# A change to a kernel

A Trainium2 kernel in raw Bass. Each change is traced through the code before it is run; then its result is given, and at the end why.

## The inputs

From the reference program:

~~~python
kernel_name = 'mk_vit_tower_d2_tok_img1024_r4_1f72a9'
~~~

The reference program's inputs, by name, type and shape:

~~~text
x: float32 [64, 3, 168, 168]
L0_tok_pixel_masks: float32 [4, 1, 168, 168]
L0_tok_conv_w: float32 [256, 3, 14, 14]
L0_tok_class_emb: float32 [256]
L0_tok_la_ln_q_g: float32 [256]
L0_tok_la_ln_q_b: float32 [256]
L0_tok_la_wq: float32 [256, 256]
L0_tok_la_ln_kv_g: float32 [256]
L0_tok_la_ln_kv_b: float32 [256]
L0_tok_la_wkv: float32 [256, 512]
L0_tok_la_proj_w: float32 [256, 256]
L0_tok_la_proj_b: float32 [256]
L0_tok_ga_ln_q_g: float32 [256]
L0_tok_ga_ln_q_b: float32 [256]
L0_tok_ga_wq: float32 [256, 256]
L0_tok_ga_ln_kv_g: float32 [256]
L0_tok_ga_ln_kv_b: float32 [256]
L0_tok_ga_wkv: float32 [256, 512]
L0_tok_ga_proj_w: float32 [256, 256]
L0_tok_ga_proj_b: float32 [256]
L0_tok_mod_w: float32 [256, 256]
L0_tok_mod_b: float32 [256]
L0_attn_W_Iq: float32 [128, 256]
L0_attn_W_Ik: float32 [128, 256]
L0_attn_W_Iw: float32 [4, 256]
L0_attn_gate_bias: float32 [4]
L0_attn_head_importance_bias: float32 [16]
L0_attn_W_q: float32 [256, 256]
L0_attn_W_k: float32 [256, 256]
L0_attn_W_v: float32 [256, 256]
L0_attn_W_gv: float32 [256, 256]
L0_attn_W_go: float32 [256, 256]
L0_attn_W_o: float32 [256, 256]
L0_ffn_g1: float32 [256]
L0_ffn_g2: float32 [256]
L0_ffn_Wq: float32 [256, 256]
L0_ffn_Wkc: float32 [64, 256]
L0_ffn_Wvc: float32 [64, 256]
L0_ffn_Wo: float32 [256, 256]
L0_ffn_Wr: float32 [8, 256]
L0_ffn_expert_bias: float32 [8]
L0_ffn_sW1: float32 [256, 256]
L0_ffn_sW2: float32 [256, 256]
L0_ffn_sW3: float32 [256, 256]
L0_ffn_eW1: float32 [8, 256, 256]
L0_ffn_eW2: float32 [8, 256, 256]
L0_ffn_eW3: float32 [8, 256, 256]
L1_attn_W_Q: float32 [8, 256, 32]
L1_attn_W_K: float32 [8, 256, 32]
L1_attn_W_V: float32 [8, 256, 32]
L1_attn_W_G: float32 [256, 256]
L1_attn_W_O: float32 [256, 256]
L1_attn_gn_weight: float32 [256]
L1_attn_gn_bias: float32 [256]
L1_ffn_W1: float32 [1024, 256]
L1_ffn_b1: float32 [1024]
L1_ffn_W2: float32 [256, 1024]
L1_ffn_b2: float32 [256]
~~~

## The kernel

This version passes the check below. Parts that the changes do not touch are left out, as marked.

~~~python
from contextlib import ExitStack
import numpy as np
import concourse.bass as bass
from concourse import mybir
F32 = mybir.dt.float32
ALU = mybir.AluOpType
ACT = mybir.ActivationFunctionType
AX = mybir.AxisListType
P = 128
B = 64
HB = B // 2
T = 17
# ... lines 13 to 16 left out
NJ = 9
ITERS = 8
XC = NJ * P
# ... lines 20 to 22 left out
NT = B * T
NH = HB * T
NWH = HB * HW
CH = NH // 2
LC = NWH // 2
QC = C // 4
FIXED = T * 256 + T * T * 4 + NJ * C + 2 * T * 16
# ... lines 30 to 33 left out
EPS_LN = 1e-5
# ... lines 35 to 49 left out
def build(nc, a, out):
    ctx = ExitStack()
    with ctx:
# ... lines 53 to 55 left out
        def sem(name):
            if name not in sems:
                sems[name] = ctx.enter_context(nc.semaphore(name))
            return sems[name]
        ps = ctx.enter_context(nc.psum_tensor("ps", [P, 8, 512], F32))
        hT, xT, yT, oT = (sb(n, [P, 2, NT]) for n in ("hT", "xT", "yT", "oT"))
# ... lines 62 to 90 left out
        prodW = take(NJ * C)
# ... lines 92 to 100 left out
        kv_flat = take(NJ * 2 * KVS)
        kv_raw = kv_flat.rearrange("p (j s n) -> p j s n", j=NJ, s=2)
# ... lines 103 to 114 left out
        sc = take(NJ * 8)
# ... lines 116 to 168 left out
        NORMS = [("lnga", 0), ("ln0", 0), ("lnga", 1), ("ln0", 1), ("ln1", 0), ("rms1", 0), ("rms2", 0),
                 ("ln2", 0), ("ln1", 1), ("rms1", 1), ("rms2", 1), ("ln2", 1), ("ln3", 0), ("ln3", 1)]
        NORM_BANKS = {"lnga": X4, "ln0": X4, "ln1": Y4, "rms1": Y4, "rms2": Y4, "ln2": X4, "ln3": X4}
# ... lines 172 to 179 left out
        def _(sp):
# ... lines 181 to 206 left out
            for g in range(XRING, ITERS * NCG):
                sp.wait_ge(sem("conv_evac"), 2 * (g - XRING) + 2)
                load_x(g)
            sp.wait_ge(sem("win_done"), ITERS)
# ... lines 211 to 226 left out
            for s in range(2):
                for c in range(2):
                    sp.wait_ge(sem("final"), 4 * s + 2 * c + 2)
                    load(out[:, :, cols(s, c)], hT[:, :, cols(s, c)], "out_done")
            sp.wait_ge(sem("out_done"), 64)
        @block.tensor
        def _(pe):
# ... lines 234 to 255 left out
            def conv(i, beside=None):
                for g in range(2 * NCG):
                    c, m = g // 2, g % 2
                    r = (NCG * i + c) % XRING
                    if m == 0:
                        pe.wait_ge(sem(f"x_in{r}"), 32 * ((NCG * i + c) // XRING + 1))
                    after(pe, "conv_evac", 6 * i + g - 1)
                    for kk in range(4):
                        mm(ps[:, g % 2, 0:CONV_N], w_conv[:, kk, m * P:(m + 1) * P],
                           x_main[r][:, kk, :], start=(kk == 0), stop=False)
                    mm(ps[:, g % 2, 0:CONV_N], w_convr[0:K_REST, m * P:(m + 1) * P],
                       x_rest[r][0:K_REST, :], start=False, stop=True).then_inc(sem("conv_ready"), 1)
                    if beside and g in beside:
                        beside[g]()
            def window_kv(i, drained=()):
                waits(drained)
                for j in range(NJ):
                    if j % 3 == 0:
                        pe.wait_ge(sem("conv_evac"), 6 * i + 2 * (j // 3) + 2)
                    b = 2 + 2 * (j % 2)
                    after(pe, "kv_evac", 9 * i + j - 1)
                    for s in range(2):
                        for kk in range(2):
                            last = mm(ps[:, b + s, 0:KVN], patch_emb[:, kk, j * P:(j + 1) * P],
                                      w_kvc[:, kk, s, 0:KVN], start=(kk == 0), stop=(kk == 1))
                    last.then_inc(sem("kv_ready"), 1)
                pe.wait_ge(sem("sums_ready"), i + 1)
                after(pe, "win_done", i - 1)
                st = ps[:, 6 + i % 2, :]
                for j in range(NJ):
                    mm(st[:, 300 + j:301 + j], sq_sum[:, j * P:(j + 1) * P], avg[:, 0:1], start=True, stop=True)
                mm(st[:, 309:310], rsq_sum, avg[:, 0:1], start=True, stop=True)
                for kk in range(2):
# ... lines 289 to 295 stand in the diff
                        for m in range(2):
                            last = nc.tensor.transpose(ps[:, X4[g], (2 * i + m) * P:(2 * i + m + 1) * P],
                                                       aggW[:, 2 * g + i, m * P:(m + 1) * P], ident[:, :])
                    last.then_inc(sem("aggT_ready"), 1)
            def linear(name, s, w, src, n, banks, src_ready, drained=(), used=None):
                waits(drained)
                for c in range(2):
                    waits(src_ready(c))
                    for m in range(2):
                        for k in range(2):
                            last = mm(ps[:, banks[2 * c + m], 0:n], w[:, k, m * P:(m + 1) * P],
                                      src[:, k, cols(s, c, n)], start=(k == 0), stop=(k == 1))
                        last.then_inc(sem(name + "_ready"), 1)
            def norm_stats(name, s, src, n, src_ready, drained=()):
                banks = NORM_BANKS[name]
                waits(drained)
                for c in range(2):
                    waits(src_ready(c))
                    if not name.startswith("rms"):
                        for k in range(2):
                            mm(ps[:, banks[2 * c], 0:n], avg[:, :], src[:, k, cols(s, c, n)],
                               start=(k == 0), stop=(k == 1))
                    after(pe, *norm(name, s, "sq", c + 1))
                    for k in range(2):
                        last = mm(ps[:, banks[2 * c + 1], 0:n], avg[:, :], sqb[:, spot(name, s, c) % 2, k, 0:n],
                                  start=(k == 0), stop=(k == 1))
                    last.then_inc(sem("norm_stat"), 1)
            def to_images(name, s, w, src, n, nt, banks, src_ready, drained=()):
                groups = (nt + 1) // 2
                waits(drained)
# ... lines 326 to 333 left out
                                          src[:, k, s * NH + t * HB:s * NH + (t + 1) * HB], w[:, k, q, :],
                                          start=(k == 0), stop=(k == 1), skip_group_check=True)
                    last.then_inc(sem(name + "_ready"), 1)
            spread = ident[:, :].rearrange("p (m r b) -> p r m b", m=2, r=2)
            def to_channels(name, s, src, nt, banks, ready, drained=()):
                waits(drained)
                pe.wait_ge(sem(ready), s + 1)
                for g in range((nt + 7) // 8):
                    for t in range(8 * g, min(8 * g + 8, nt)):
                        for r in range(2):
                            last = mm(ps[64 * r:64 * r + 64, banks[g], (t % 8) * QC:(t % 8 + 1) * QC]
                                      .rearrange("p (m b) -> p m b", m=2),
                                      src[:, t, 0:QC], spread[:, r], start=True, stop=True, skip_group_check=True)
                    last.then_inc(sem(name + "_ready"), 1)
            def token_ready(name, s, n=CH):
                return lambda t: [norm(name, s, "out", min(2, ((t + 1) * HB - 1) // n + 1))]
            def local_output(s):
                agg_transposes(s)
                linear("proj", s, w_proj, xT, LC, X4, lambda c: [("aggT_used", 2 * s + c + 1)],
                       [("w_tok_in", 80), ("aggT_used", 2 * s + 2)])
            def patch_output(s):
# ... lines 355 to 361 stand in the diff
                    last = mm(ps[:, 2, 0:2], avg[:, :], small[:, 2 * k:2 * k + 2], start=(k == 0), stop=(k == 1))
                last.then_inc(sem("cls_stat"), 1)
            def class_query():
                pe.wait_ge(sem("cls_bcast"), 1)
                pe.wait_ge(sem("w_tok_in"), 80)
                for q in range(4):
                    for k in range(2):
                        last = mm(ps[32 * q:32 * q + 32, 3, 0:QC], small[:, 16 + 64 * k:16 + 64 * k + 32],
                                  w_gq[:, k, q, :], start=(k == 0), stop=(k == 1))
                last.then_inc(sem("gq_ready"), 1)
            def global_kv(s):
                to_images("gkv", s, w_gkv, xT, 128, HW, X4, lambda t: [("lnga_aff", 2 * s + t // 8 + 1)],
                          [norm("lnga", s, "out", 2)])
            def class_output(s):
                to_channels("gagg", s, small[:, 272:336].unsqueeze(1), 1, X4, "gatt_done", [("gkv_used", 8 * s + 8), ("kv_evac", NJ * 6)])
                pe.wait_ge(sem("gagg_used"), s + 1)
                for m in range(2):
                    for k in range(2):
                        last = mm(ps[:, 3 + m, 0:HB], w_gproj[:, k, m * P:(m + 1) * P],
                                  oT[:, k, s * NH:s * NH + HB], start=(k == 0), stop=(k == 1))
                    last.then_inc(sem("gproj_ready"), 1)
            def ln0_stats(s):
                norm_stats("ln0", s, hT, CH, lambda c: [], [("h_tok", 4 * s + 4), ("h_cls", 2 * s + 2)])
            def att0_qkv(s):
                to_images("qkv0", s, w_qkvg, xT, 256, T, X4, token_ready("ln0", s),
                          [("w_attn_in", 48), norm("ln0", s, "out", 2)])
            def att0_gate(s):
                linear("go", s, w_go, xT, CH, X4, lambda c: [], [("qkv0_used", 9 * s + 9)])
            def of_tokens(ap, i):
                return ap.rearrange("p (t b) -> p b t", b=HB)[:, i, :]
            def att0_channels(s):
                to_channels("att0", s, qkv(s, 256), T, Y4, "att0_done", [("win_done", ITERS), ("moe_used", 4 * s)])
            def att0_output(s):
                linear("wo", s, w_o, oT, CH, Y4, lambda c: [("att0_gated", 2 * s + c + 1)], [("att0_used", 3 * s + 3)])
                norm_stats("ln1", s, hT, CH, lambda c: [("wo_used", 4 * s + 2 * c + 2)], [("wo_used", 4 * s + 4)])
            def mqa_scores(s):
                t_ = mqa_of[s]
                linear("mq", s, w_mq, yT, CH, Y4, lambda c: [norm("rms1", s, "out", c + 1)],
                       [norm("ln1", s, "out", 2), ("w_ffn_in", 48)])
                pe.wait_ge(sem("mq_used"), 4 * s + 3)
                for c in range(2):
                    for k in range(2):
                        last = mm(ps[:, Y4[c], 0:CH], w_mk[:, k, :], yT[:, k, cols(s, c)],
                                  start=(k == 0), stop=(k == 1))
                    last.then_inc(sem("mk_ready"), 1)
                for g in range(8):
                    for k in range(2):
                        for j in range(4):
                            last = mm(ps[32 * j:32 * j + T, Y4[2], g * QC:(g + 1) * QC],
                                      of_tokens(yT[:, k, s * NH:(s + 1) * NH], 4 * g + j), w_mv[:, k, :],
# ... lines 412 to 443 left out
            def att1_output(s):
                linear("mo", s, w_mo, oT, CH, Y4, lambda c: [("att1_used", 4 * s + 4)])
                norm_stats("rms2", s, xT, CH, lambda c: [("mo_used", 4 * s + 2 * c + 2)], [("mo_used", 4 * s + 4)])
            def router(s):
                after(pe, *norm("rms2", s, "out", 2))
                for t in range(5):
                    n = min(P, NH - t * P)
                    for k in range(2):
                        c0 = s * NH + t * P
                        last = mm(ps[0:n, Y4[0], t * NEXP:(t + 1) * NEXP], yT[:, k, c0:c0 + n], w_r[:, k, :],
# ... lines 454 to 467 left out
            def experts(s, c, drained=()):
                base = 36 * s + 18 * c
                waits(drained)
                after(pe, "moe_used", 4 * s + 2 * c)
                for n in range(18 + 2):
                    if n < 18:
# ... lines 474 to 476 left out
                        for w in range(2):
                            for k in range(2):
                                last = mm(ps[:, 2 + 2 * (n % 2) + w, 0:CH], w_exp[:, e, w, k, m * P:(m + 1) * P],
                                          yT[:, k, cols(s, c)], start=(k == 0), stop=(k == 1))
# ... lines 481 to 492 left out
            def retention_stats(s):
                norm_stats("ln2", s, hT, CH, lambda c: [("moe_used", 4 * s + 2 * c + 2)])
            def retention_qkv(s):
                to_images("qkv2", s, w_l1qkv, xT, 192, T, X4, token_ready("ln2", s),
                          [("w_l1_in", 128), norm("ln2", s, "out", 2)])
            def retention_gate(s):
                linear("g", s, w_l1g, xT, CH, X4, lambda c: [], [("qkv2_used", 9 * s + 9)])
# ... lines 500 to 505 left out
                linear("l1o", s, w_l1o, oT, CH, Y4, lambda c: [("att2_gated", 2 * s + c + 1)],
                       [("att2_used", 3 * s + 3), ("gam_used", 1)])
            def mlp(s):
                pe.wait_ge(sem("tern_done"), 1)
                norm_stats("ln3", s, hT, CH, lambda c: [("l1o_used", 4 * s + 2 * c + 2)],
                           [("qkv2_used", 18), ("g_used", 8), ("l1o_used", 4 * s + 4)])
                after(pe, *norm("ln3", s, "out", 2))
                for c in range(2):
                    k0 = 2 * s + c
                    for f in range(8):
                        after(pe, "hid_done", 8 * k0 + f - 3)
                        for k in range(2):
                            last = mm(ps[:, Y4[f % 4], 0:CH], w_t1[:, k, f * P:(f + 1) * P],
                                      xT[:, k, cols(s, c)], start=(k == 0), stop=(k == 1))
                        last.then_inc(sem("fc1_ready"), 1)
                    pe.wait_ge(sem("hid_done"), 8 * k0 + 8)
                    for m in range(2):
                        for f in range(8):
                            last = mm(ps[:, X4[2 * c + m], 0:CH], w_t2[:, f, m * P:(m + 1) * P],
                                      hid[:, c, f, :], start=(f == 0), stop=(f == 7))
                        last.then_inc(sem("fc2_ready"), 1)
            pe.wait_ge(sem("w_conv_in"), 32)
# ... lines 528 to 541 stand in the diff
            window_kv(7)
            local_output(1)
            patch_output(1)
            lnga_stats(1)
            global_kv(1)
            att0_channels(0)
            class_output(1)
            ln0_stats(1)
            att0_output(0)
            att0_qkv(1)
            mqa_scores(0)
            att0_gate(1)
            mqa_weigh(0)
            att1_output(0)
            router(0)
            combine(0)
            experts(0, 0)
            experts(0, 1)
            att0_channels(1)
            retention_stats(0)
            att0_output(1)
            retention_qkv(0)
# ... lines 564 to 570 left out
            experts(1, 1)
            att2_channels(0)
            retention_stats(1)
            att2_output(0)
            retention_qkv(1)
            retention_gate(1)
            mlp(0)
            att2_channels(1)
            att2_output(1)
            mlp(1)
        @block.scalar
        def _(act):
            A = nc.scalar.activation
            def waits(pairs):
                for s, value in pairs:
                    after(act, s, value)
            def window_rstd(i):
                act.wait_ge(sem("var10"), i + 1)
                A(st10, st10, ACT.Ln).then_inc(sem("ln10"), 1)
                act.wait_ge(sem("ln10"), i + 1)
                A(st10, st10, ACT.Exp, scale=-0.5).then_inc(sem("rstd10"), 1)
# ... lines 592 to 598 stand in the diff
                    act.wait_ge(sem("conv_ready"), 6 * i + g + 1)
                    if g == 0:
# ... lines 601 to 612 stand in the diff
                    act.wait_ge(sem("kv_ready"), 9 * i + j + 1)
                    b = 2 + 2 * (j % 2)
                    A(kv_raw[:, j, :, 0:KVN], ps[:, b:b + 2, 0:KVN], ACT.Copy).then_inc(sem("kv_evac"), 1)
                    if beside and j in beside:
                        beside[j]()
            def norm_act(name, s, src, n, src_ready, drained=()):
                banks = NORM_BANKS[name]
                waits(drained)
                for c in range(2) if name != "rms1" else ():
                    waits(src_ready(c))
                    after(act, "norm_stat", norm(name, s, "stat", c + 1)[1] - 2)
                    A(sqb[:, spot(name, s, c) % 2, :, 0:n], src[:, :, cols(s, c, n)],
                      ACT.Square).then_inc(sem("norm_sq"), 1)
                if not name.startswith("rms"):
                    for c in range(2):
                        after(act, *norm(name, s, "stat", c + 1))
                        after(act, "norm_out", spot(name, s, c) - 1)
                        A(lnv[:, spot(name, s, c) % 2, 0:n], ps[:, banks[2 * c], 0:n],
                          ACT.Square).then_inc(sem("norm_mu2"), 1)
                for c in range(2):
                    r = lnv[:, spot(name, s, c) % 2, 0:n]
# ... lines 634 to 646 left out
                    else:
                        last = A(to, src, ACT.Copy)
                    last.then_inc(sem(name + "_used"), 1)
            def channels_evac(name, s, banks):
                for g in range(3):
                    n = min(8, T - 8 * g)
                    act.wait_ge(sem(name + "_ready"), 3 * s + g + 1)
                    c0 = s * NH + 8 * g * HB
                    A(oT[:, :, c0:c0 + n * HB].rearrange("p m (t b) -> p m t b", t=n),
                      ps[:, banks[g], 0:n * QC].rearrange("p (t m b) -> p m t b", t=n, m=2),
                      ACT.Copy).then_inc(sem(name + "_used"), 1)
            def local_output(s):
                for g in range(2):
                    act.wait_ge(sem("aggT_ready"), 2 * s + g + 1)
                    c0 = s * NH + 2 * g * P
                    A(xT[:, :, c0:c0 + 2 * P].rearrange("p m (i n) -> p m i n", i=2),
                      ps[:, X4[g], :].rearrange("p (i m n) -> p m i n", i=2, m=2),
                      ACT.Copy).then_inc(sem("aggT_used"), 1)
            def patch_output(s):
                for c in range(2):
                    for m in range(2):
# ... lines 668 to 673 stand in the diff
                    for m in range(2):
                        y = xT[:, m, cols(s, c, LC)]
                        last = A(y, y, ACT.Identity, bias=v("ga_ln_kv_b", m), scale=v("ga_ln_kv_g", m))
                    last.then_inc(sem("lnga_aff"), 1)
            def class_norm():
                act.wait_ge(sem("cls_var"), 1)
                A(small[:, 8:9], small[:, 8:9], ACT.Ln).then_inc(sem("cls_ln"), 1)
                act.wait_ge(sem("cls_ln"), 1)
                A(small[:, 8:9], small[:, 8:9], ACT.Exp, scale=-0.5).then_inc(sem("cls_rstd"), 1)
            def global_kv(s):
                if s == 1:
                    act.wait_ge(sem("win_done"), ITERS)
                images_evac("gkv", s, qkv(s, 128), 128, HW, X4)
            def ga_exp(s):
                act.wait_ge(sem("gsc_max"), s + 1)
                A(gs, gs, ACT.Exp, scale=C ** -0.5).then_inc(sem("gsc_exp"), 1)
            def class_output(s):
                act.wait_ge(sem("gagg_ready"), s + 1)
                A(oT[:, :, s * NH:s * NH + HB], ps[:, 2, 0:QC].rearrange("p (m b) -> p m b", m=2),
                  ACT.Copy).then_inc(sem("gagg_used"), 1)
            def ln0(s):
                norm_act("ln0", s, hT, CH, lambda c: [("h_tok", 4 * s + 4), ("h_cls", 2 * s + 2)])
            def att0_qkv(s):
                act.wait_ge(sem("gatt_done"), s + 1)
                images_evac("qkv0", s, qkv(s, 256), 256, T, X4, gate=True)
            def att0_gate(s):
                for c in range(2):
                    for m in range(2):
                        act.wait_ge(sem("go_ready"), 4 * s + 2 * c + m + 1)
                        A(yT[:, m, cols(s, c)], ps[:, X4[2 * c + m], 0:CH], ACT.Sigmoid).then_inc(sem("go_used"), 1)
# ... lines 704 to 708 left out
            def att0_output(s):
                norm_act("ln1", s, hT, CH, lambda c: [("wo_used", 4 * s + 2 * c + 2)])
                norm_act("rms1", s, xT, CH, lambda c: [])
# ... lines 712 to 723 left out
            def mqa_exp(s):
                t_ = mqa_of[s]
                act.wait_ge(sem("att1_max"), s + 1)
                A(t_.p3[:, :, 0:T], t_.p3[:, :, 0:T], ACT.Exp, scale=QC ** -0.5).then_inc(sem("att1_exp"), 1)
# ... lines 728 to 739 left out
            def att1_output(s):
                norm_act("rms2", s, xT, CH, lambda c: [("mo_used", 4 * s + 2 * c + 2)])
# ... lines 742 to 758 left out
            def retention_stats(s):
                norm_act("ln2", s, hT, CH, lambda c: [("moe_used", 4 * s + 2 * c + 2)])
            def retention_qkv(s):
                images_evac("qkv2", s, qkv(s, 192), 192, T, X4)
            def retention_gate(s):
                for c in range(2):
                    for m in range(2):
                        act.wait_ge(sem("g_ready"), 4 * s + 2 * c + m + 1)
                        A(yT[:, m, cols(s, c)], ps[:, X4[2 * c + m], 0:CH], ACT.Silu).then_inc(sem("g_used"), 1)
            def group_norm(s):
                act.wait_ge(sem("gn_var"), s + 1)
                A(S[:, 0:34], S[:, 0:34], ACT.Ln).then_inc(sem("gn_ln"), 1)
                act.wait_ge(sem("gn_ln"), s + 1)
                A(S[:, 0:34], S[:, 0:34], ACT.Exp, scale=-0.5).then_inc(sem("gn_rstd"), 1)
            def mlp(s):
                norm_act("ln3", s, hT, CH, lambda c: [("l1o_used", 4 * s + 2 * c + 2)])
                for c in range(2):
                    k0 = 2 * s + c
                    for f in range(8):
                        act.wait_ge(sem("fc1_ready"), 8 * k0 + f + 1)
                        if f == 0:
                            after(act, "fc2_ready", 2 * k0 - 2)
                        A(hid[:, c, f, :], ps[:, Y4[f % 4], 0:CH], ACT.Relu,
                          bias=v("b1", f)).then_inc(sem("hid_done"), 1)
            def ln_exp_table():
                nc.scalar.preload_act_table_set("natural_log_exp_and_others")
            ln_exp_table()
# ... lines 786 to 799 stand in the diff
            conv_evac(7)
            kv_evac(7)
            att_exp("att0", 0, 4, 16 ** -0.5)
            window_rstd(7)
# ... lines 804 to 809 stand in the diff
            class_output(1)
            ln0(1)
# ... lines 812 to 820 stand in the diff
            combine(0)
            experts(0, 0, 8, lambda: att_exp("att0", 1, 4, 16 ** -0.5))
            experts(0, 1)
            ln_exp_table()
            att0_channels(1)
            retention_stats(0)
            att0_output(1)
            retention_qkv(0)
            mqa_scores(1)
            mqa_exp(1)
            mqa_weigh(1)
            retention_gate(0)
            ln_exp_table()
            att1_output(1)
            router(1)
            combine(1)
            experts(1, 0)
            experts(1, 1, 7, lambda: group_norm(0))
            ln_exp_table()
            channels_evac("att2", 0, Y4)
            retention_stats(1)
            retention_qkv(1)
            retention_gate(1)
            ln_exp_table()
# ... lines 845 to 849 left out
        def _(dve):
# ... lines 851 to 889 left out
            sc3 = sc.rearrange("p (j h) -> p j h", j=NJ)
            def window_sums(i):
                s, r = i // 4, i % 4
                dve.wait_ge(sem("conv_evac"), 6 * i + 6)
                after(dve, "stat_ready", i)
                link(V.tensor_reduce(red_sq, patch_emb.rearrange("p m (j n) -> p m n j", j=NJ), AX.X, ALU.add))
                link(V.tensor_scalar(red, red_sq, 1.0 / NJ, None, ALU.mult))
                V.tensor_copy(yT[:, :, s * NH + r * P:s * NH + (r + 1) * P], red)
# ... lines 898 to 900 left out
            def window_scores(i):
                dve.wait_ge(sem("stat_ready"), i + 1)
                dve.wait_ge(sem("kv_evac"), 9 * i + 9)
                st = ps[:, 6 + i % 2, :]
                V.tensor_copy(mean10[:, 0:NJ], kv_raw[:, :, 0, C])
                link(V.tensor_copy(mean10[:, NJ:NJ + 1], st[:, C:C + 1]))
                link(V.tensor_tensor(mean10, mean10, mean10, ALU.mult))
                link(V.tensor_tensor(st10, st[:, 300:310], mean10, ALU.subtract))
                V.tensor_scalar(st10, st10, 0.0, EPS_LN, ALU.max, ALU.add).then_inc(sem("var10"), 1)
                dve.wait_ge(sem("rstd10"), i + 1)
                link(V.scalar_tensor_tensor(out=q_win, in0=st[:, 0:C], scalar=st10[:, NJ:NJ + 1],
                                            in1=bias_row[:, 2 * C:3 * C], op0=ALU.mult, op1=ALU.add))
                prod3 = prodW.rearrange("p (j n) -> p j n", j=NJ)
                V.tensor_tensor(qk_tmp, q_win, bias_row[:, 0:C], ALU.mult)
                link(V.tensor_tensor(prod3, kv_raw[:, :, 0, 0:C],
                                     q_win.unsqueeze(1).to_broadcast([P, NJ, C]), ALU.mult))
                V.tensor_reduce(qb8, qk_tmp.rearrange("p (h d) -> p h d", h=8), AX.X, ALU.add)
                link(V.tensor_reduce(sc, prodW.rearrange("p (a d) -> p a d", d=32), AX.X, ALU.add))
                r9 = st10[:, 0:NJ].unsqueeze(2).to_broadcast([P, NJ, 8])
                link(V.tensor_tensor(sc3, sc3, r9, ALU.mult))
                link(V.tensor_tensor(sc3, sc3, qb8.unsqueeze(1).to_broadcast([P, NJ, 8]), ALU.add))
                link(V.tensor_reduce(sm8, sc.rearrange("p (j h) -> p h j", j=NJ), AX.X, ALU.max))
                V.tensor_tensor(sc3, sc3, sm8.unsqueeze(1).to_broadcast([P, NJ, 8]),
                                ALU.subtract).then_inc(sem("sc_max"), 1)
# ... lines 925 to 931 stand in the diff
                link(V.tensor_tensor(sc3, sc3, qb8.unsqueeze(1).to_broadcast([P, NJ, 8]), ALU.mult))
                link(V.tensor_tensor(sc3, sc3, r9, ALU.mult))
                link(V.tensor_tensor(prodW.rearrange("p (j h d) -> p j h d", j=NJ, h=8),
                                     kv_raw[:, :, 1, 0:C].rearrange("p j (h d) -> p j h d", h=8),
                                     sc3.unsqueeze(3).to_broadcast([P, NJ, 8, 32]), ALU.mult))
                link(V.tensor_reduce(qk_tmp, prodW.rearrange("p (j n) -> p n j", j=NJ), AX.X, ALU.add))
                V.tensor_tensor(aggW[:, i % 4, :], qk_tmp, bias_row[:, C:2 * C], ALU.add).then_inc(sem("win_done"), 1)
                dve.wait_ge(sem("win_done"), i + 1)
            def norm_dve(name, s, src, dst, n, eps, gain=None, drained=()):
                banks = NORM_BANKS[name]
                centred = not name.startswith("rms")
                waits(drained)
                x = []
                for c in range(2):
                    r = lnv[:, spot(name, s, c) % 2, 0:n]
                    cc = cols(s, c, n)
                    if name != "rms1":
                        after(dve, *norm(name, s, "stat", c + 1))
                    if name == "rms1":
                        after(dve, "norm_out", spot(name, s, c) - 1)
                        link(V.tensor_tensor(r, r, r, ALU.mult))
                        link(V.tensor_tensor(r, r, sqb[:, c, 0, 0:n], ALU.mult))
                        V.tensor_scalar(r, r, eps, None, ALU.add).then_inc(sem("norm_var"), 1)
                    elif centred:
                        after(dve, *norm(name, s, "mu2", c + 1))
                        link(V.tensor_tensor(r, ps[:, banks[2 * c + 1], 0:n], r, ALU.subtract))
                        if name == "ln1":
                            V.tensor_scalar(sqb[:, c, 0, 0:n], r, 0.0, None, ALU.max)
                        V.tensor_scalar(r, r, 0.0, eps, ALU.max, ALU.add).then_inc(sem("norm_var"), 1)
                        x.append(mark(V.tensor_tensor(
                            dst[:, :, cc], src[:, :, cc],
                            ps[:, banks[2 * c], 0:n].unsqueeze(1).to_broadcast([P, 2, n]), ALU.subtract)))
                    else:
                        after(dve, "norm_out", spot(name, s, c) - 1)
                        V.tensor_scalar(r, ps[:, banks[2 * c + 1], 0:n], eps, None,
                                        ALU.add).then_inc(sem("norm_var"), 1)
                for c in range(2):
                    r = lnv[:, spot(name, s, c) % 2, 0:n]
                    cc = cols(s, c, n)
                    after(dve, *norm(name, s, "rstd", c + 1))
                    if centred:
                        need(x[c])
                        last = V.tensor_tensor(dst[:, :, cc], dst[:, :, cc],
                                               r.unsqueeze(1).to_broadcast([P, 2, n]), ALU.mult)
                    else:
                        for m in range(2):
                            last = V.scalar_tensor_tensor(out=dst[:, m, cc], in0=src[:, m, cc], scalar=v(gain, m),
                                                          in1=r, op0=ALU.mult, op1=ALU.mult)
                    last.then_inc(sem("norm_out"), 1)
            gq = small[:, 144:144 + QC]
            def class_query():
# ... lines 983 to 991 left out
                V.tensor_scalar(small[:, 8:9], small[:, 8:9], 0.0, EPS_LN, ALU.max, ALU.add).then_inc(sem("cls_var"), 1)
# ... lines 993 to 1008 left out
            def local_out(s):
                for c in range(2):
                    for m in range(2):
                        dve.wait_ge(sem("proj_ready"), 4 * s + 2 * c + m + 1)
                        y = yT[:, m, cols(s, c, LC)]
                        V.scalar_tensor_tensor(out=y, in0=ps[:, X4[2 * c + m], 0:LC], scalar=v("la_proj_b", m),
                                               in1=y, op0=ALU.add, op1=ALU.add).then_inc(sem("local_out"), 1)
# ... lines 1016 to 1036 left out
            def class_token(s):
                for m in range(2):
                    dve.wait_ge(sem("gproj_ready"), 2 * s + m + 1)
                    V.tensor_scalar(hT[:, m, s * NH + NWH:(s + 1) * NH], ps[:, 3 + m, 0:HB], small[:, 4 + m:5 + m],
                                    None, ALU.add).then_inc(sem("h_cls"), 1)
# ... lines 1042 to 1155 left out
            def att0_gated(s):
                for c in range(2):
                    dve.wait_ge(sem("att0_used"), 3 * s + min(3, ((c + 1) * CH - 1) // 256 + 1))
                    dve.wait_ge(sem("go_used"), 4 * s + 4)
                    V.tensor_tensor(oT[:, :, cols(s, c)], oT[:, :, cols(s, c)], yT[:, :, cols(s, c)],
                                    ALU.mult).then_inc(sem("att0_gated"), 1)
            def add_to_h(name, s, banks):
                for c in range(2):
                    for m in range(2):
                        y = hT[:, m, cols(s, c)]
                        dve.wait_ge(sem(name + "_ready"), 4 * s + 2 * c + m + 1)
                        V.tensor_tensor(y, y, ps[:, banks[2 * c + m], 0:CH], ALU.add).then_inc(sem(name + "_used"), 1)
            def att0_output(s):
                add_to_h("wo", s, Y4)
                norm_dve("ln1", s, hT, xT, CH, EPS_LN)
                for c in range(2):
                    after(dve, *norm("ln1", s, "out", c + 1))
                    link(V.tensor_tensor(hT[:, :, cols(s, c)], hT[:, :, cols(s, c)], xT[:, :, cols(s, c)], ALU.add))
                norm_dve("rms1", s, xT, yT, CH, EPS_RMS, gain="g1")
            def att1_output(s):
                for c in range(2):
                    for m in range(2):
                        pb = ps[:, Y4[2 * c + m], 0:CH]
                        dve.wait_ge(sem("mo_ready"), 4 * s + 2 * c + m + 1)
                        V.tensor_tensor(hT[:, m, cols(s, c)], hT[:, m, cols(s, c)], pb, ALU.add)
                        V.tensor_tensor(xT[:, m, cols(s, c)], xT[:, m, cols(s, c)], pb,
                                        ALU.add).then_inc(sem("mo_used"), 1)
                norm_dve("rms2", s, xT, yT, CH, EPS_RMS, gain="g2")
# ... lines 1184 to 1221 left out
            def experts(s, c, between):
# ... lines 1223 to 1236 left out
                for m in range(2):
                    y = hT[:, m, cols(s, c)]
                    V.tensor_tensor(y, y, ps[:, m, 0:CH], ALU.add).then_inc(sem("moe_used"), 1)
            def att2_norm(s):
# ... lines 1241 to 1252 left out
                V.tensor_scalar(S[:, 0:34], S[:, 0:34], 1.0 / 32, EPS_LN, ALU.mult, ALU.add).then_inc(sem("gn_var"), 1)
# ... lines 1254 to 1257 left out
            def att2_gated(s):
                for c in range(2):
# ... lines 1260 to 1265 left out
                    V.tensor_tensor(oT[:, :, cols(s, c)], oT[:, :, cols(s, c)], yT[:, :, cols(s, c)],
# ... lines 1267 to 1270 left out
                                apply_absolute_value=True).then_inc(sem("gam_sum"), 1)
            def ternary_thresholds():
                dve.wait_ge(sem("gam_ready"), 1)
                V.tensor_scalar(gam[:, 2:4], ps[:, Y4[3], 0:2], 1.0 / 1024, EPS_LN, ALU.mult,
                                ALU.add).then_inc(sem("gam_used"), 1)
                dve.wait_ge(sem("gam_used"), 1)
                link(V.tensor_scalar(gam[:, 4:6], gam[:, 2:4], 0.5, None, ALU.mult))
                link(V.tensor_scalar(gam[:, 6:8], gam[:, 2:4], -0.5, None, ALU.mult))
            def ternary_weights():
                for w in range(2):
                    raw, t_ = exp_flat[:, 2048 * w:2048 * (w + 1)], tern[:, 2048 * w:2048 * (w + 1)]
                    link(V.tensor_scalar(t_, raw, gam[:, 6 + w:7 + w], None, ALU.is_lt))
                    last = V.scalar_tensor_tensor(out=t_, in0=raw, scalar=gam[:, 4 + w:5 + w], in1=t_,
                                                  op0=ALU.is_gt, op1=ALU.subtract)
                last.then_inc(sem("tern_done"), 1)
            def final(s, c, m):
                y = hT[:, m, cols(s, c)]
                dve.wait_ge(sem("fc2_ready"), 4 * s + 2 * c + m + 1)
                V.scalar_tensor_tensor(out=y, in0=ps[:, X4[2 * c + m], 0:CH], scalar=v("b2", m), in1=y,
                                       op0=ALU.add, op1=ALU.add).then_inc(sem("final"), 1)
            class_query()
            for i in range(4):
# ... lines 1293 to 1309 stand in the diff
            window_scores(6)
            run(att, CUT_SCORES[1] - CUT_SCORES[0])
            window_output(6)
            window_sums(7)
            run(att)
            softmax_shift("att0", 4)
            window_scores(7)
            window_output(7)
            local_out(1)
            softmax_scale("att0", 0, 4)
            run(att_w, CUT_WEIGH[0])
            norm_dve("lnga", 1, yT, xT, LC, EPS_LN, drained=[("proj_ready", 8)])
            run(att_w)
            done("att0", 0)
            global_attention(1)
            att0_gated(0)
            class_token(1)
            norm_dve("ln0", 1, hT, xT, CH, EPS_LN, drained=[("gkv_ready", 16)])
            att0_output(0)
            att, att_w = att0_scores(1), att0_weigh(1)
            run(att, 2)
# ... lines 1331 to 1348 left out
            norm_dve("ln2", 0, hT, xT, CH, EPS_LN)
# ... lines 1350 to 1375 left out
            norm_dve("ln2", 1, hT, xT, CH, EPS_LN)
# ... lines 1377 to 1380 left out
            norm_dve("ln3", 0, hT, xT, CH, EPS_LN)
# ... lines 1382 to 1392 left out
            norm_dve("ln3", 1, hT, xT, CH, EPS_LN)
# ... lines 1394 to 1427 left out
def lay_out(i):
# ... lines 1429 to 1434 left out
    x = x.reshape(ITERS, PATCH_K, NCG, CONV_N).transpose(0, 2, 1, 3).reshape(ITERS * NCG, PATCH_K, CONV_N)
    wc = t("conv_w").reshape(C, PATCH_K).T
    a = {
        "x_main": x[:, 0:512].reshape(ITERS * NCG, 4, P, CONV_N).transpose(0, 2, 1, 3),
# ... lines 1439 to 1476 left out
~~~

## The check

Each version is built for the chip and then run in the instruction-level simulator with its race detector on. The run must end, and the outputs must be finite and agree with the reference within bounds. A version can fail by a data race, a semaphore race, a deadlock, NaN or inf, wrong values, a read of memory that it has not written, or a refusal by the build. The simulator fills memory that was never written with NaN and refuses most reads of bytes that still belong to an earlier tile.

## Change 1, to the kernel above

~~~diff
--- before.py
+++ after.py
@@ -289,7 +289,7 @@
                     last = mm(st[:, 0:KVN], red[:, kk, :], w_lqc[:, kk, 0:KVN], start=(kk == 0), stop=(kk == 1))
                 last.then_inc(sem("stat_ready"), 1)
             def agg_transposes(s):
-                pe.wait_ge(sem("kv_evac"), NJ * (5 if s == 0 else ITERS))
+                pe.wait_ge(sem("kv_evac"), NJ * 4 * (s + 1))
                 for g in range(2):
                     pe.wait_ge(sem("win_done"), 4 * s + 2 * g + 2)
                     for i in range(2):
@@ -355,7 +355,7 @@
                 linear("mod", s, w_mod, yT, LC, X4, lambda c: [("local_out", 4 * s + 2 * c + 2)],
                        [("local_out", 4 * s + 4)])
             def lnga_stats(s):
-                norm_stats("lnga", s, yT, LC, lambda c: [], [("h_tok", 4 * s + 4)])
+                norm_stats("lnga", s, yT, LC, lambda c: [], [("h_tok", 4 * s + 4), ("kv_evac", NJ * (5 + 3 * s))])
             def class_stats():
                 pe.wait_ge(sem("cls_cols"), 1)
                 for k in range(2):
@@ -528,14 +528,17 @@
             pe.wait_ge(sem("bank_filled"), 1)
             conv(0, {0: weight_means, 1: kv_bias, 2: q_bias, 3: class_stats, 5: class_query})
             window_kv(0, [("w_kv_ready", 1), ("gq_used", 1)])
-            for i in range(1, 5):
+            for i in range(1, 4):
                 conv(i)
                 window_kv(i)
-            conv(5, {0: lambda: local_output(0), 2: lambda: patch_output(0), 3: lambda: lnga_stats(0)})
+            conv(4)
+            local_output(0)
+            patch_output(0)
+            window_kv(4, [("h_tok", 4)])
+            conv(5, {2: lambda: lnga_stats(0)})
             global_kv(0)
             window_kv(5, [("gkv_used", 8)])
-            conv(6, {0: lambda: class_output(0), 3: lambda: ln0_stats(0)})
-            att0_qkv(0)
+            conv(6, {0: lambda: class_output(0), 1: lambda: ln0_stats(0), 4: lambda: att0_qkv(0)})
             att0_gate(0)
             window_kv(6, [("go_used", 4)])
             conv(7)
@@ -592,7 +595,7 @@
             def window_exp(i):
                 act.wait_ge(sem("sc_max"), i + 1)
                 A(sc, sc, ACT.Exp, scale=C ** -0.5).then_inc(sem("sc_exp"), 1)
-            def conv_evac(i, beside=None):
+            def conv_evac(i, beside=None, rstd_at=0, exp_at=2):
                 for g in range(2 * NCG):
                     c, m = g // 2, g % 2
                     pc = slice(c * CONV_N, (c + 1) * CONV_N)
@@ -601,12 +604,12 @@
                         after(act, "sums_ready", i)
                     A(patch_emb[:, m, pc], ps[:, g % 2, 0:CONV_N], ACT.Copy)
                     A(patch_sq[:, m, pc], ps[:, g % 2, 0:CONV_N], ACT.Square).then_inc(sem("conv_evac"), 1)
-                    if g == 0 and i > 0:
-                        window_rstd(i - 1)
-                    if g == 2 and i > 0:
-                        window_exp(i - 1)
                     if beside and g in beside:
                         beside[g]()
+                    if g == rstd_at and i > 0:
+                        window_rstd(i - 1)
+                    if g == exp_at and i > 0:
+                        window_exp(i - 1)
             def kv_evac(i, beside=None):
                 after(act, "win_done", i)
                 for j in range(NJ):
@@ -668,6 +671,7 @@
                         act.wait_ge(sem("mod_ready"), 4 * s + 2 * c + m + 1)
                         A(hT[:, m, cols(s, c, LC)], ps[:, X4[2 * c + m], 0:LC], ACT.Identity,
                           bias=v("mod_b", m)).then_inc(sem("h_tok"), 1)
+            def lnga(s):
                 norm_act("lnga", s, yT, LC, lambda c: [("local_out", 4 * s + 2 * c + 2)])
                 for c in range(2):
                     after(act, *norm("lnga", s, "out", c + 1))
@@ -786,14 +790,17 @@
             act.wait_ge(sem("w_first_in"), 64)
             conv_evac(0, {4: class_norm})
             kv_evac(0)
-            for i in range(1, 5):
+            for i in range(1, 4):
                 conv_evac(i)
                 kv_evac(i)
-            conv_evac(5, {0: lambda: local_output(0), 3: lambda: patch_output(0)})
+            conv_evac(4)
+            local_output(0)
+            patch_output(0)
+            kv_evac(4)
+            conv_evac(5, {2: lambda: lnga(0)}, exp_at=3)
             global_kv(0)
             kv_evac(5, {4: lambda: ga_exp(0)})
-            conv_evac(6, {0: lambda: class_output(0), 3: lambda: ln0(0)})
-            att0_qkv(0)
+            conv_evac(6, {0: lambda: class_output(0), 1: lambda: ln0(0), 4: lambda: att0_qkv(0)}, 1, 3)
             att0_gate(0)
             ln_exp_table()
             kv_evac(6)
@@ -804,6 +811,7 @@
             window_exp(7)
             local_output(1)
             patch_output(1)
+            lnga(1)
             global_kv(1)
             att0_channels(0)
             ga_exp(1)
@@ -812,9 +820,10 @@
             att0_output(0)
             att0_qkv(1)
             mqa_scores(0)
+            ln_exp_table()
+            mqa_exp(0)
             att0_gate(1)
             ln_exp_table()
-            mqa_exp(0)
             mqa_weigh(0)
             att1_output(0)
             router(0)
@@ -925,7 +934,7 @@
             def window_output(i):
                 r9 = st10[:, 0:NJ].unsqueeze(2).to_broadcast([P, NJ, 8])
                 dve.wait_ge(sem("sc_exp"), i + 1)
-                if i >= 4:
+                if i == 4:
                     dve.wait_ge(sem("aggT_ready"), 2)
                 link(V.tensor_reduce(sm8, sc.rearrange("p (j h) -> p h j", j=NJ), AX.X, ALU.add))
                 link(V.reciprocal(qb8, sm8))
@@ -1293,17 +1302,17 @@
                 window_sums(i)
                 window_scores(i)
                 window_output(i)
+            local_out(0)
             window_sums(4)
             window_scores(4)
-            local_out(0)
+            norm_dve("lnga", 0, yT, xT, LC, EPS_LN, drained=[("proj_ready", 4)])
             window_output(4)
-            norm_dve("lnga", 0, yT, xT, LC, EPS_LN, drained=[("proj_ready", 4)])
             window_sums(5)
             global_attention(0)
+            class_token(0)
+            norm_dve("ln0", 0, hT, xT, CH, EPS_LN, drained=[("gkv_ready", 8)])
             window_scores(5)
-            class_token(0)
             window_output(5)
-            norm_dve("ln0", 0, hT, xT, CH, EPS_LN, drained=[("gkv_ready", 8)])
             window_sums(6)
             att, att_w = att0_scores(0), att0_weigh(0)
             run(att, 2 + CUT_SCORES[0])
~~~

### Trace

1. The hunks in order.
- PE `agg_transposes`: the `kv_evac` wait becomes `NJ * 4 * (s + 1)`, 36 or 72 (was 45 or 72). Guards the X4 banks.
- PE `lnga_stats`: adds `("kv_evac", NJ * (5 + 3 * s))`, 45 or 72.
- PE main: `local_output(0)` and `patch_output(0)` sit between `conv(4)` and `window_kv(4, [("h_tok", 4)])`; `lnga_stats(0)` beside conv 5 g=2; `ln0_stats(0)` beside conv 6 g=1, `att0_qkv(0)` beside g=4.
- ACT `conv_evac`: parameters `rstd_at`, `exp_at`; `beside` now runs before rstd and exp.
- ACT `lnga(s)` split from `patch_output`; main order mirrors PE; `lnga(1)` added; `mqa_exp(0)` before `att0_gate(1)`.
- DVE `window_output`: the `aggT_ready` wait only at i=4.
- DVE main: `local_out(0)` before `window_sums(4)`, lnga norm before `window_output(4)`, class token and ln0 norm before `window_scores(5)`.

2. Can the transposes start with `kv_evac` at 36? PE has issued only window_kv(0..3), which is 4*9 = 36 groups, and `kv_evac` 36 means all were read out. Then `win_done` >= 2 and >= 4. ACT supplies window 3's rstd at g=0 and exp at g=2 of `conv_evac(4)`, ahead of its `local_output(0)`, so DVE reaches win_done 4. For s=1 the value is 72, as before. The two waits cover both the banks and `aggW`.

3. The section around conv 4, traced for a cycle. PE transposes give aggT_ready 1, 2; ACT `local_output(0)` gives aggT_used 1, 2; PE proj gives proj_ready 1..4; DVE `local_out(0)`, directly after `window_output(3)`, gives local_out 1..4; PE mod waits 2 and 4; ACT `patch_output(0)` gives h_tok 4; PE `window_kv(4)` waits h_tok 4, so kv matmuls overwrite banks only after the last mod read. No engine needs anything later on its own queue. `w_tok_in` 80 was already awaited by `class_query` in conv 0.

4. Does `local_out(0)` read a stale `yT`, now that it follows `window_output(3)` immediately? The Trainium skill warns that same-engine program order on VectorE does not protect a read after write. `window_sums(0)` to `window_sums(3)` wrote those columns, and `window_output(3)` ends with `dve.wait_ge(sem("win_done"), i + 1)`, an increment on a later DVE instruction. The engine queue is strict FIFO, so the earlier write is behind that wait. `window_sums(4)` writes yT at NH onward (s=1), disjoint. Closed.

5. Window 4. DVE `window_sums(4)` needs conv_evac 30, done. PE `window_kv(4)` needs sums_ready 5 and win_done 3, then gives stat_ready 5. ACT `kv_evac(4)` waits win_done 4, then kv_evac reaches 45. DVE `window_scores(4)` gives var10 = 5; ACT, in `conv_evac(5)` g=0, passes sums_ready 5 and runs rstd(4). DVE finishes with sc_max 5 and enters the lnga norm.

6. Lnga beside g=2. PE conv(5) g=2 waits conv_evac 31, met after ACT g=0. PE then enters `lnga_stats(0)`: h_tok 4 and kv_evac 45 hold, so the kv readers of X4 are out. ACT evacuates g=2, then squares, giving norm_sq; PE gives norm_stat; ACT gives mu2; DVE gives norm_var and norm_out; ACT applies the affine. PE issues g=3 afterwards, ACT evacuates it, then `exp_at=3` runs exp(4) with sc_max 5 already present. DVE `window_output(4)` follows. The norm precedes this output on DVE and its ACT half precedes exp on ACT, so the orders agree.

7. Does the norm between scores and output destroy live window data? Live are `st10`, `sc` and `kv_raw`. The norm writes `lnv` and `xT` columns of s=0; `sqb` is written by ACT. Allocation of `lnv` and `sqb` is left out. The old ACT sequence could already write them while `window_output(4)` ran, since its inputs were only local_out and PE stats; no aliasing appears in printed lines. xT is protected by `drained=[("proj_ready", 4)]`. `kv_raw` is refilled only by `kv_evac(5)`, which waits win_done 5.

8. Window 5. `global_kv(0)` waits lnga out 2 and lnga_aff; ACT mirrors it. DVE `window_sums(5)` needs conv_evac 36, then `global_attention(0)`. ACT's `ga_exp(0)` is at j=4 of `kv_evac(5)`, and PE's kv groups do not need sums_ready until after j=8. `window_kv(5)` then gets sums_ready 6 and win_done 4. No cycle with DVE waiting for gsc_exp.

9. Conv 6. PE g=0, then `class_output(0)`: gatt_done, gkv_used 8, kv_evac 54. ACT copies at g=0 beside, PE gives gproj_ready 2, DVE `class_token(0)` gives h_cls 2. PE g=1 waits conv_evac 36, already met, then `ln0_stats(0)`; ACT evacuates g=1, then `ln0(0)`, then rstd(5). DVE order is class token, ln0 norm, `window_scores(5)`: ACT's ln0 before rstd(5) matches exactly. With the default `rstd_at=0` ACT would have waited var10 before ln0; the call passes 1, 3. Exp(5) comes at g=3 after sc_max 6.

10. Is the class column of hT visible to the DVE norm that follows it at once? Its first read waits the ln0 stat, which PE increments only after waiting h_cls 2. The chain reaches back to the write. Gproj banks 3 and 4 are released by the same h_cls. xT is released by gkv_ready 8.

11. `att0_qkv(0)` at g=4. PE g=4 waits conv_evac 39; X4 is released by ln0 out 2. ACT evacuates g=4, then passes gatt_done 1 and drains the images; PE then issues g=5, whose wait is 40. DVE `window_output(5)` may now overlap ACT writes into qkv(0). That buffer must survive windows 6 and 7 while `att0_scores(0)` interleaves with them, and `FIXED` counts T*256 separately from NJ*C, so it is not window scratch. The `gate=True` branch is left out. `w_attn_in` is needed slightly earlier; the SP ring loop contains only `load_x` and what follows waits win_done 8, so no printed load can be held back by this move.

12. `window_output` for i=5..7 drops the aggT wait. DVE passed aggT_ready >= 2 at i=4 on the same queue, and no second-half transpose overlaps incorrectly: s=1 waits win_done 6 and 8. Closed.

13. `mqa_exp(0)` before `att0_gate(1)` on ACT. Could att1_max depend on go_used of s=1? In the printed lines its consumer is `att0_gated(1)`, which also waits att0_used from `att0_channels(1)`, issued on PE after `experts(0, 1)`, far later. PE's `att0_gate(1)` fills four different banks without waiting on ACT's readout, so PE is not blocked. The middle DVE lines are left out. `ln_exp_table()` precedes the exp, and again follows the sigmoid. ACT in experts and beyond is unchanged.

14. Norm counters: order lnga0, ln0 0, lnga1, ln0 1 is still followed on PE, ACT and DVE; `lnga(1)` stands directly after `patch_output(1)`, equal to the old body. `lnga_stats(1)` waits 72, already reached.

15. Weighing: no cycle, bank reuse or stale read was found. The riskiest new access is the kv matmuls of window 4 over banks just used by mod, closed by `window_kv(4, [("h_tok", 4)])`, with the lnga statistics after them closed by kv_evac 45. Remaining doubt lies in left-out aliasing and DVE order around mqa. The forecast is a pass.

Verdict before the run: it passes the check (chance of passing: 87 in 100).

### Result

The version passed the check.

## Why change 1 passed

A near version deadlocked:

~~~text
DeadlockException: Deadlock detected!
simulate(): machine quiescent with 41 timeline(s) still parked — deadlock:
  core 0 I-127: parked on SemWait { wait: SyncWait { sync_type: semaphore, id: 109, ant_name: Some("conv_evac"), wait_mode: sem_ge_imm, wait_value: Some(34), wait_reg: None }, receive_overhead_ns: 0 }
  core 0 I-4056: parked on SemWait { wait: SyncWait { sync_type: semaphore, id: 121, ant_name: Some("conv_ready"), wait_mode: sem_ge_imm, wait_value: Some(33), wait_reg: None }, receive_overhead_ns: 8 }
[cut]
~~~

From that version to this one:

~~~diff
--- before.py
+++ after.py
@@ -536,5 +536,5 @@
             patch_output(0)
             window_kv(4, [("h_tok", 4)])
-            conv(5, {1: lambda: lnga_stats(0)})
+            conv(5, {2: lambda: lnga_stats(0)})
             global_kv(0)
             window_kv(5, [("gkv_used", 8)])
~~~

The tightest place is the meeting of PE and ACT inside conv 5. `lnga_stats(0)` cannot finish without ACT's squares, since it has `after(pe, *norm(name, s, "sq", c + 1))`. ACT produces them only in `conv_evac(5, {2: lambda: lnga(0)}, exp_at=3)`, after its wait for g=2, which is 6*5+2+1 = 33.

PE has `conv(5, {2: lambda: lnga_stats(0)})`, so group 2 raises `conv_ready` to 33 before PE enters the statistics. ACT then reaches `lnga(0)` and both proceed. DVE runs the lnga norm before `window_output(4)`, which matches `exp_at=3`.

The near version used key 1. PE had issued only g=0 and g=1, so `conv_ready` stood at 32 when it waited for the first square. I-4056 is parked on `conv_ready` 33, which is exactly ACT's g=2 wait. PE's own wait is likely among the cut lines. I-127, on `conv_evac` 34, is likely SP's input-ring wait: ACT had evacuated two groups, giving 32. It is a consequence.

The rule comes from the code: each engine issues in order, so the group ACT awaits must precede PE's blocking wait. The message confirms it.

The trace in hindsight. The forecast was right. Step 6 decided it: PE issues g=2 before `lnga_stats(0)`, and ACT runs `lnga(0)` only after evacuating g=2. Step 9 did the same for ln0 and `rstd_at` 1. 

Step 15 names the window 4 kv matmuls as riskiest; the near run shows the conv 5 meeting breaks by one group.

Steps 7, 11 and 13 rest partly on left-out lines: the placement of `lnv`, `sqb` and `qkv(s, ...)`, the load of `w_attn_in`, and the producer of `att1_max`. Step 7 weighs `window_output(4)` but not the tail of `window_scores(4)`, beside which ACT's lnga may now run. The simulator pass settles these doubts for the check only; the chip was not run.

To carry over. When a block that hands data between PE and ACT is moved inside paired conv loops, compare the group index on both sides: before PE waits for what ACT's half produces, PE must already have issued every group that ACT awaits before that half, and DVE's order must match where ACT's rstd and exp fall.
